# A change to a kernel

A Trainium2 kernel in Tile. Each change is traced through the code before it is run; then its result is given, and at the end why.

## The inputs

From the reference program:

~~~python
kernel_name = 'mk_sandwich_d1_jaxref_r4_36db59'
~~~

The reference program's inputs, by name, type and shape:

~~~text
L0_attn_x: float32 [8, 512, 512]
L0_attn_W_dkv: float32 [512, 128]
L0_attn_b_dkv: float32 [128]
L0_attn_W_dq: float32 [512, 128]
L0_attn_b_dq: float32 [128]
L0_attn_W_uk: float32 [128, 0]
L0_attn_b_uk: float32 [0]
L0_attn_W_uv: float32 [128, 512]
L0_attn_b_uv: float32 [512]
L0_attn_W_uq: float32 [128, 0]
L0_attn_b_uq: float32 [0]
L0_attn_W_qr: float32 [128, 512]
L0_attn_b_qr: float32 [512]
L0_attn_W_kr: float32 [512, 512]
L0_attn_b_kr: float32 [512]
L0_attn_W_o: float32 [512, 512]
L0_attn_b_o: float32 [512]
L0_ffn_SU_ug: float32 [512]
L0_ffn_SU_dp: float32 [2048]
L0_ffn_Wscale_ug: float32 [4096]
L0_ffn_Wscale_dp: float32 [512]
L0_ffn_W_up: float32 [2048, 512]
L0_ffn_W_gate: float32 [2048, 512]
L0_ffn_W_down: float32 [512, 2048]
~~~

## The kernel

This version passes the check below. Parts that the changes do not touch are left out, as marked.

~~~python
import math
from contextlib import ExitStack
import concourse.bass as bass
import concourse.tile as tile
from concourse import mybir
from concourse.bass import ds, ts
from concourse.masks import make_identity
from concourse._compat import with_exitstack
F32 = mybir.dt.float32
BF16 = mybir.dt.bfloat16
I32 = mybir.dt.int32
AF = mybir.ActivationFunctionType
ALU = mybir.AluOpType
AX = mybir.AxisListType
P = 128
NB, S, D = 8, 512, 512
DH, GH = 32, 4
NK = D // P
NT = S // P
INTER = 2048
NI = INTER // P
EPS = 1e-5
QSCALE = 1.0 / math.sqrt(DH)
C_BDKV, C_BDQ, C_BKR, C_BQR = 0, 1, 2, 6
C_SU, C_SUDP, C_WSU, C_WSG, C_BUV, C_END = 10, 14, 30, 46, 62, 66
@with_exitstack
def sandwich_kernel(
    ctx: ExitStack,
# ... lines 29 to 34 left out
    wqr: bass.AP,
    wo: bass.AP,
    b_o: bass.AP,
    ws_dp: bass.AP,
    pvec: bass.AP,
    w_upT: bass.AP,
    w_gateT: bass.AP,
    w_downT: bass.AP,
    had: bass.AP,
    rope: bass.AP,
    out: bass.AP,
):
# ... lines 47 to 53 stand in the diff
    make_identity(nc, ident)
    nhalf = const.tile([P, NT], F32, name="nhalf")
    nc.vector.memset(nhalf, -0.5)
    pv = const.tile([P, C_END], F32, name="pv")
    nc.gpsimd.dma_start(out=pv, in_=pvec)
    h128 = const.tile([P, P], F32, name="h128")
    wsdp_bc = const.tile([P, D], F32, name="wsdp_bc")
    su = const.tile([P, NK, 1], F32, name="su")
    nc.vector.tensor_scalar_mul(su[:, :, 0], pv[:, C_SU : C_SU + NK], 1.0 / math.sqrt(D))
    wsu = const.tile([P, NI], F32, name="wsu")
    nc.vector.tensor_mul(wsu, pv[:, C_WSU : C_WSU + NI], pv[:, C_SUDP : C_SUDP + NI])
# ... lines 65 to 94 stand in the diff
        ps_o = actx.enter_context(tc.tile_pool(name="ps_o", bufs=1, space=PSUM))
        ps_f = actx.enter_context(tc.tile_pool(name="ps_f", bufs=1, space=PSUM))
        rdram = actx.enter_context(
            tc.tile_pool(name="rd", bufs=2, space=bass.MemoryType.DRAM)
        )
        actx.enter_context(tc.manual_schedule())
        xs, xr = {}, {}
        def load_x(b, by=1):
            xs[b] = xpool.tile([P, NT, D], F32, tag="x", name=f"x{b}")
            xv = x[b].rearrange("(c p) d -> p c d", p=P)
# ... lines 105 to 111 stand in the diff
        wdq_sb = wa.tile([P, NK, P], F32, name="wdq_sb")
        wkr_sb = wa.tile([P, NK, D], F32, name="wkr_sb")
        wuv_sb = wa.tile([P, D], F32, name="wuv_sb")
        wqr_sb = wa.tile([P, D], F32, name="wqr_sb")
        wo_sb = wa.tile([P, NK, D], F32, name="wo_sb")
        cs = wa.tile([P, 2, S], F32, name="cs")
        nc.sync.dma_start(out=wdq_sb, in_=wdq.rearrange("(k p) m -> p k m", p=P))
        nc.sync.dma_start(out=wkr_sb, in_=wkr.rearrange("(k p) m -> p k m", p=P))
        nc.sync.dma_start(out=wqr_sb, in_=wqr)
        nc.sync.dma_start(out=cs, in_=rope)
        nc.sync.dma_start(out=wdkv_sb, in_=wdkv.rearrange("(k p) m -> p k m", p=P))
        nc.sync.dma_start(out=wuv_sb, in_=wuv)
        nc.sync.dma_start(out=wo_sb, in_=wo.rearrange("(k p) m -> p k m", p=P))
        nc.sync.dma_start(out=h128, in_=had)
        nc.sync.dma_start(out=wsdp_bc, in_=ws_dp.partition_broadcast(P))
        ident_b = wa.tile([P, P], BF16, name="ident_b")
        nc.vector.tensor_copy(ident_b, ident)
        ones_b = wa.tile([P, P], BF16, name="ones_b")
# ... lines 130 to 139 stand in the diff
            m = wa.tile([P, NT, GH, DH], BF16, name=f"parts{i}")
            nc.vector.memset(m, 0.0)
            parts.append(m)
        swap = [(i + DH // 2) % DH for i in range(DH)]
        xn, xT, cT, qT, kT, vv = {}, {}, {}, {}, {}, {}
        def bank(wide, name):
            if wide:
                return ps_s.tile([P, 2, S], F32, tag="s", name=name)[:, 0, :]
            return ps_f.tile([P, S], F32, tag="f", name=name)
# ... lines 149 to 155 stand in the diff
                    repv[:, k, :], ident, 0.0, pv[:, C_BUV + k : C_BUV + k + 1], ALU.mult, ALU.add
                )
            ps = bank(False, "ps_bo")
            for k in range(NK):
                nc.tensor.matmul(
# ... lines 161 to 167 stand in the diff
                )
            upper_row()
            nc.vector.tensor_scalar_mul(bo3, hi, ident[:, 0:1])
            nc.vector.tensor_sub(lin, lin, hi)
            upper_row()
            nc.vector.scalar_tensor_tensor(bo3, hi, ident[:, 1:2], bo3, ALU.mult, ALU.add)
            nc.vector.tensor_sub(lin, lin, hi)
            nc.vector.scalar_tensor_tensor(bo3, lin, ident[:, 2:3], bo3, ALU.mult, ALU.add)
# ... lines 176 to 203 stand in the diff
        def x_flip(b, t, wide=False):
            if t == 0:
                xT[b] = xt_p.tile([P, NK, S], F32, tag="xT", name=f"xT_{b}")
            ps = bank(wide, f"xt_{b}_{t}").rearrange("p (k q) -> p k q", k=NK)
            for k in range(NK):
                nc.tensor.transpose(ps[:, k, :], xn[b, t][:, ts(k, P)], ident)
            nc.scalar.copy(xT[b][:, :, ts(t, P)], ps)
        def compress(b, what, wide=False):
            w, col = {"ckv": (wdkv_sb, C_BDKV), "cq": (wdq_sb, C_BDQ)}[what]
            ps = bank(wide, f"ps_{what}_{b}")
            for k in range(NK):
                nc.tensor.matmul(
                    ps, lhsT=w[:, k, :], rhs=xT[b][:, k, :], start=(k == 0), stop=(k == NK - 1)
                )
            c = cproj.tile([P, S], F32, tag=what, name=f"{what}_{b}")
            nc.scalar.activation(c, ps, AF.Identity, bias=pv[:, col : col + 1])
            cT[b, what] = c
        def rotate(dst, ps, bias, scale, name):
# ... lines 222 to 228 stand in the diff
                nc.gpsimd.tensor_add(dst, lin, rot)
            turns.append(rest)
        turns = []
        def turn():
            while turns:
                turns.pop(0)()
        def key(b, g, wide=False):
            if g == 0:
                kT[b] = qkv.tile([P, NK, S], F32, tag="kT", name=f"kT_{b}")
            ps = bank(wide, f"ps_k_{b}_{g}")
            for k in range(NK):
                nc.tensor.matmul(
                    ps,
                    lhsT=wkr_sb[:, k, ts(g, P)],
                    rhs=xT[b][:, k, :],
# ... lines 244 to 246 left out
            rotate(kT[b][:, g, :], ps, pv[:, C_BKR + g : C_BKR + g + 1], 1.0, f"k{b}_{g}")
        def query(b, g, wide=False):
            if g == 0:
                qT[b] = qkv.tile([P, NK, S], F32, tag="qT", name=f"qT_{b}")
            ps = bank(wide, f"ps_q_{b}_{g}")
            nc.tensor.matmul(
                ps, lhsT=wqr_sb[:, ts(g, P)], rhs=cT[b, "cq"], start=True, stop=True
            )
            rotate(qT[b][:, g, :], ps, bqs[:, g : g + 1], QSCALE, f"q{b}_{g}")
        def value(b, t, wide=False):
            if t == 0:
                vv[b] = qkv.tile([P, NT, D], F32, tag="v", name=f"v_{b}")
            ps = bank(wide, f"ps_v_{b}_{t}")
            nc.tensor.matmul(
# ... lines 261 to 266 stand in the diff
            b, g = divmod(n, NK)
            if qc == 0:
                nms[n] = sm.tile([P, NT, GH], F32, tag="nm", name=f"nm_{n}")
            sp = [
                ps_s.tile([P, 2, S], F32, tag="s", name=f"s_{n}_{qc}_{h}") for h in range(2)
            ]
            for j in range(GH):
                rows = slice(j * DH, (j + 1) * DH)
                nc.tensor.matmul(
                    sp[j // 2][:, j % 2, :],
                    lhsT=qT[b][rows, g, ts(qc, P)],
                    rhs=kT[b][rows, g, :],
# ... lines 279 to 281 left out
            for h in range(2):
                nc.vector.tensor_reduce(
                    nms[n][:, qc, 2 * h : 2 * h + 2], sp[h], AX.X, ALU.max, negate=True
# ... lines 285 to 291 left out
        def bias_rows(n):
            ps = ps_f.tile([P, NT, P], BF16, tag="f", name=f"ps_b_{n}")
            for qc in range(NT):
                nc.tensor.transpose(
                    ps[:, qc, :], parts[n % 2][:, qc].rearrange("p j r -> p (j r)"), ident_b
                )
            brow[n] = sm.tile([P, NT, P], BF16, tag="brow", name=f"brow_{n}")
            nc.scalar.copy(brow[n], ps)
        def scores_t(n, c):
            b, g = divmod(n, NK)
            sp = [
                ps_s.tile([P, 2, S], F32, tag="s", name=f"t_{n}_{c}_{h}") for h in range(2)
            ]
            for j in range(GH):
                rows = slice(j * DH, (j + 1) * DH)
                nc.tensor.matmul(
                    sp[j // 2][:, j % 2, :],
                    lhsT=ones_b[rows, :],
                    rhs=brow[n][rows].rearrange("p t q -> p (t q)"),
# ... lines 311 to 313 left out
            for j in range(GH):
                rows = slice(j * DH, (j + 1) * DH)
                nc.tensor.matmul(
                    sp[j // 2][:, j % 2, :],
                    lhsT=kT[b][rows, g, ts(c, P)],
                    rhs=qT[b][rows, g, :],
# ... lines 320 to 322 left out
            for h in range(2):
                pt[n, c, h] = pp.tile(
                    [P, 2, S], F32, tag=f"p{c % 2}{h}", name=f"p_{n}_{c}_{h}", bufs=3 - c % 2
# ... lines 326 to 331 left out
        def weigh(n, c):
            b, g = divmod(n, NK)
            if c == 0:
                o_ps[n] = ps_o.tile([P, S], F32, tag="o", name=f"ops_{n}")
# ... lines 336 to 343 left out
            if c == NT - 1:
                o_sb[n] = op.tile([P, S], F32, tag="osb", name=f"osb_{n}")
                nc.scalar.copy(o_sb[n], o_ps[n])
        def sums(n):
            ps = ps_f.tile([P, S], F32, tag="f", name=f"l_{n}")
            for c in (0, 2):
                for j in range(GH):
                    nc.tensor.matmul(
                        ps[j * DH : (j + 1) * DH, :],
                        lhsT=ones_f,
                        rhs=pt[n, c, j // 2][:, j % 2, :],
                        start=c == 0,
# ... lines 356 to 361 stand in the diff
                rows = slice(j * DH, (j + 1) * DH)
                nc.sync.dma_start(out=lc[n][rows, :], in_=rec[n][j * DH : j * DH + 1, :])
        def invert(n):
            rc = sm.tile([P, S // DH], F32, tag="rc", name=f"rc_{n}")
            nc.vector.reciprocal(rc, lc[n])
            rd = rdram.tile([GH, S], F32, tag="rd", name=f"rd_{n}")
            nc.sync.dma_start(out=rd.rearrange("j (c e) -> (j c) e", c=DH), in_=rc)
            for j in range(GH):
                rows = slice(j * DH, (j + 1) * DH)
                nc.sync.dma_start(out=rec[n][rows, :], in_=rd[j].partition_broadcast(DH))
        lc, oT, ys = {}, {}, {}
        def divide(n):
            b, g = divmod(n, NK)
# ... lines 375 to 400 stand in the diff
            ys[b, qc] = y, rs, shift_of(mv, rs, 1, f"y{b}_{qc}")
        def residual(b, qc):
            y, rs, sh = ys.pop((b, qc))
            nc.scalar.activation(y, y, AF.Identity, bias=sh[:, 0:1], scale=rs[:, 0:1])
            nc.gpsimd.tensor_add(y, xr[b, qc], y)
            ys[b, qc] = y
        def store(b, qc):
            nc.sync.dma_start(out=x1d[b][ts(qc, P), :], in_=ys.pop((b, qc)))
        for t in range(NT):
            x_stats(0, t)
        x_shift(0)
        for t in range(NT):
            x_norm(0, t)
# ... lines 414 to 417 left out
        query(0, 0, True)
# ... lines 419 to 421 left out
        for g in range(1, NK):
            key(0, g, True)
            turn()
            query(0, g, True)
            turn()
        for t in range(NT):
            value(0, t, True)
        AHEAD = NT + 2
        for u in range(AHEAD):
            row_max(*divmod(u, NT))
            if u == NT - 1:
                split(0)
        bias_rows(0)
# ... lines 435 to 441 stand in the diff
            0: (x_flip, 1, 1), 2: (value, 0, 2), 4: (x_flip, 1, 2),
            8: (query, 1, 0), 10: (query, 1, 1), 14: (query, 1, 2),
        }
        BEHIND = {
            0: (value, 0, 1), 1: (key, 0, 3), 2: (query, 0, 3), 3: (value, 0, 3),
            4: (x_flip, 1, 3), 5: (compress, 1, "cq"), 6: (key, 1, 0), 7: (out_proj, -1, 0),
            8: (out_proj, -1, 1), 9: (out_proj, -1, 2), 10: (out_proj, -1, 3),
            11: (key, 1, 1), 12: (compress, 1, "ckv"), 13: (value, 1, 0), 14: (key, 1, 2),
            15: (x_flip, 2, 0),
        }
        OUT = {7: 0, 8: 1, 9: 2, 10: 3}
        def piece(table, b, i):
            if b == 0 and table is BEHIND and i == 6:
                out_bias()
            if i in table:
# ... lines 457 to 472 stand in the diff
            if b > 0 and i - 2 in OUT:
                out_shift(b - 1, OUT[i - 2])
            if b > 0 and i - 5 in OUT:
                store(b - 1, OUT[i - 5])
            if b + 2 < NB:
                if i == 4:
                    load_x(b + 2, NT)
                elif 7 <= i < 11:
                    x_stats(b + 2, i - 7)
                elif i == 11:
                    x_shift(b + 2)
        for t in range(NG * NT):
            n, c = divmod(t, NT)
            b, i = divmod(t, NK * NT)
            scores_t(n, c)
            early(b, i)
            turn()
            if c == 0 and n > 1:
                invert(n - 2)
            if c == 3 and n > 1:
                divide(n - 2)
            if t > 0:
                weigh(*divmod(t - 1, NT))
            if c % 2 == 1:
# ... lines 497 to 504 stand in the diff
            if u < NG * NT:
                row_max(*divmod(u, NT))
                if u % NT == NT - 1:
# ... lines 508 to 663 stand in the diff
        np.arange(0, DH, 2, dtype=np.float32) / np.float32(DH)
    )
    f = np.arange(S, dtype=np.float32)[:, None] * inv[None, :].astype(np.float32)
    emb = np.concatenate([f, f], axis=-1).T.astype(np.float64)
    sign = np.where(np.arange(DH) < DH // 2, -1.0, 1.0)[:, None]
    t = np.stack([np.cos(emb), np.sin(emb) * sign], axis=1).astype(np.float32)
    return np.ascontiguousarray(np.tile(t, (P // DH, 1, 1)))
def _hadamard():
    import numpy as np
    h = np.ones((1, 1), np.float32)
    while h.shape[0] < P:
        h = np.block([[h, h], [h, -h]])
    return np.ascontiguousarray(h.astype(np.float32))
def kernel(**inputs):
# ... lines 678 to 681 left out
    at = lambda n: a["L0_attn_" + n]
    ff = lambda n: a["L0_ffn_" + n]
    packed = [at("b_dkv"), at("b_dq"), at("b_kr"), at("b_qr"), ff("SU_ug"), ff("SU_dp"), ff("Wscale_ug"), at("b_uv")]
    given = {
# ... lines 686 to 694 left out
        "pvec": np.concatenate([v.reshape(-1, P) for v in packed]).T,
        "w_upT": ff("W_up").T,
        "w_gateT": ff("W_gate").T,
        "w_downT": ff("W_down").T,
        "had": _hadamard(),
# ... lines 700 to 703 left out
    for name, v in given.items():
        v = np.ascontiguousarray(v)
        arrays[f"in_{name}"] = v
        args.append(
            nc.dram_tensor(f"in_{name}", v.shape, mybir.dt.from_np(v.dtype), kind="ExternalInput").ap()
        )
    args.append(nc.dram_tensor("out_0", (NB, S, D), F32, kind="ExternalOutput").ap())
# ... lines 711 to 714 left out
~~~

## The check

Each version is built for the chip and then run in the instruction-level simulator with its race detector on. The run must end, and the outputs must be finite and agree with the reference within bounds. A version can fail by a data race, a semaphore race, a deadlock, NaN or inf, wrong values, a read of memory that it has not written, or a refusal by the build. The simulator fills memory that was never written with NaN and refuses most reads of bytes that still belong to an earlier tile. Tile gives a tile its slot at its first write; tiles of one tag take their slots in the order in which the code first writes them, while other ready work may be reordered; a deadlock over slots is found when the kernel is built. The race detector takes semaphore waits and drains, with what follows from them, as order. Queue order serves between TensorE's matmuls and transposes, except in the row-tile case below; on another engine it does not order a compute instruction's write after an earlier compute instruction's read, whatever the distance. It also counts as data races, when nothing orders them, two engines on one PSUM bank and 32-partition quadrant, reads included; two matmuls from different row tiles of one tiling mode into one bank and quadrant; and two Pool instructions in which different Q7 cores both read or both write the same 16 partitions, the cores being counted from each operand's start partition. A wait on an engine's compute instruction covers its earlier compute instructions. Most reads of SBUF or PSUM bytes last written under another tensor's name are refused, padding included.

## Change 1, to the kernel above

~~~diff
--- before.py
+++ after.py
@@ -47,7 +47,7 @@
     nc = tc.nc
     PSUM = bass.MemoryType.PSUM
     const = ctx.enter_context(tc.tile_pool(name="const", bufs=1))
-    stat = ctx.enter_context(tc.tile_pool(name="stat", bufs=6))
+    stat = ctx.enter_context(tc.tile_pool(name="stat", bufs=12))
     dram = ctx.enter_context(tc.tile_pool(name="x1", bufs=1, space=bass.MemoryType.DRAM))
     x1d = [dram.tile([S, D], F32, name=f"x1d{b}", tag=f"x1d{b}") for b in range(NB)]
     ident = const.tile([P, P], F32, name="ident")
@@ -65,30 +65,117 @@
     nc.vector.tensor_scalar_mul(wsu, wsu, 1.0 / math.sqrt(INTER))
     bqs = const.tile([P, NK], F32, name="bqs")
     nc.vector.tensor_scalar_mul(bqs, pv[:, C_BQR : C_BQR + NK], QSCALE)
-    def mean_rstd(rows, name):
-        n = len(rows)
-        mv = stat.tile([P, NT, 2], F32, tag="mv", name=f"mv_{name}")
-        for c, row in enumerate(rows):
-            st = stat.tile([P, 6], F32, tag="st", name=f"st_{name}_{c}")
-            nc.vector.bn_stats(out=st, in_=row)
-            nc.vector.bn_aggr(out=mv[:, c, :], in_=st)
+    eps = const.tile([P, NT], F32, name="eps")
+    nc.vector.memset(eps, EPS)
+    zero = const.tile([P, NT], F32, name="zero")
+    nc.vector.memset(zero, 0.0)
+    qkv = ctx.enter_context(tc.tile_pool(name="a_qkv", bufs=2))
+    xpool = ctx.enter_context(tc.tile_pool(name="a_x", bufs=1))
+    xt_p = ctx.enter_context(tc.tile_pool(name="a_xt", bufs=2))
+    def bn(dst, src, name):
+        st = stat.tile([P, 6], F32, tag="st", name=f"st_{name}")
+        nc.vector.bn_stats(out=st, in_=src)
+        nc.vector.bn_aggr(out=dst, in_=st)
+    def inverse_std(mv, n, name):
         rs = stat.tile([P, NT], F32, tag="rs", name=f"rs_{name}")
-        nc.vector.tensor_scalar_add(rs[:, :n], mv[:, :n, 1], EPS)
+        nc.vector.tensor_add(rs[:, :n], mv[:, :n, 1], eps[:, :n])
         nc.gpsimd.tensor_tensor(rs[:, :n], rs[:, :n], nhalf[:, :n], ALU.pow)
-        return mv, rs
-    def normalise(dst, src, mv, rs, c):
-        nc.vector.tensor_scalar(
-            dst, src, mv[:, c, 0:1], rs[:, c : c + 1], ALU.subtract, ALU.mult
+        return rs
+    def shift_of(mv, rs, n, name):
+        sh = stat.tile([P, NT], F32, tag="sh", name=f"sh_{name}")
+        nc.vector.tensor_mul(sh[:, :n], mv[:, :n, 0], rs[:, :n])
+        nc.vector.tensor_sub(sh[:, :n], zero[:, :n], sh[:, :n])
+        return sh
+    NP = NB // 2
+    NH = NI // 2
+    units = [(p, i, w) for p in range(NP) for i in range(NH) for w in "gu"]
+    A11, A12, S3, A22, S1, S2, S4 = range(7)
+    wsrc = {"g": w_gateT, "u": w_upT}
+    wsd, wt = {}, {}
+    wdd = dram.tile([P, NI * D], F32, name="wdd", tag="wdd")
+    def load_unit(p, i, what):
+        u = units.index((p, i, what))
+        pool, tag = (xpool, "x") if u % 3 == 0 else (xt_p, "xT")
+        t = pool.tile([P, NT, D], F32, tag=tag, name=f"w_{p}_{i}_{what}")
+        w = t.rearrange("p t d -> p (t d)").rearrange("p (s k m) -> p s k m", k=2, m=P)
+        wt[p, i, what] = w
+        if p > 0:
+            nc.sync.dma_start(
+                out=w[:, 0:7].rearrange("p s k m -> p (s k m)"), in_=wsd[i, what]
+            )
+            return
+        for h in range(2):
+            nc.sync.dma_start(
+                out=w[:, 2 * h : 2 * h + 2].rearrange("p s k m -> p (s k) m"),
+                in_=wsrc[what][:, ts(i + h * NH, P)].rearrange("(k p) m -> p k m", p=P),
+            )
+    def combine(i, what):
+        w = wt[0, i, what]
+        nc.gpsimd.tensor_add(w[:, S1], w[:, S3], w[:, A22])
+        nc.gpsimd.tensor_sub(w[:, S3], w[:, A11], w[:, S3])
+        nc.gpsimd.tensor_sub(w[:, S2], w[:, S1], w[:, A11])
+        nc.gpsimd.tensor_sub(w[:, S4], w[:, A12], w[:, S2])
+    def keep_unit(i, what):
+        wsd[i, what] = dram.tile([P, 7 * 2 * P], F32, name=f"wsd_{i}_{what}", tag=f"wsd{i}{what}")
+        nc.sync.dma_start(
+            out=wsd[i, what], in_=wt[0, i, what][:, 0:7].rearrange("p s k m -> p (s k m)")
         )
+    rows = [(b, t) for b in range(NB) for t in range(NT)]
+    room = {}
+    xrow, xflat, xb = {}, {}, {}
+    def in_load(j):
+        b, t = rows[j]
+        xrow[j] = room["xin"](f"xin_{b}_{t}")
+        nc.sync.dma_start(out=xrow[j], in_=x1d[b][ts(t, P), :])
+    def in_stats(j):
+        mv = stat.tile([P, NT, 2], F32, tag="mvf", name=f"mvf_{j}")
+        bn(mv[:, 0, :], xrow[j], f"f{j}")
+        xrow[j] = xrow[j], mv, inverse_std(mv, 1, f"f{j}")
+    def in_norm(j):
+        xr_, mv, rs = xrow[j]
+        sh = shift_of(mv, rs, 1, f"f{j}")
+        nc.scalar.activation(xr_, xr_, AF.Identity, bias=sh[:, 0:1], scale=rs[:, 0:1])
+        xrow[j] = xr_
+    def in_flip(j):
+        ps = room["bank"](f"fxt_{j}").rearrange("p (k q) -> p k q", k=NK)
+        for k in range(NK):
+            nc.tensor.transpose(ps[:, k, :], xrow[j][:, ts(k, P)], ident)
+        xflat[j] = room["flat"](f"xflat_{j}")
+        nc.vector.tensor_mul(xflat[j], ps, su.to_broadcast([P, NK, P]))
+    def in_had(j):
+        b, t = rows[j]
+        if t == 0:
+            xb[b] = qkv.tile([P, NK, S], F32, tag=("kT", "qT")[b % 2], name=f"xb_{b}")
+        ps = room["bank"](f"fxh_{j}").rearrange("p (k q) -> p k q", k=NK)
+        nc.tensor.matmul(ps, lhsT=h128, rhs=xflat[j], start=True, stop=True)
+        z, a = room["z"](f"xz_{j}"), room["a"](f"xa_{j}")
+        nc.scalar.copy(z, ps)
+        zv = z.rearrange("p (a t) q -> p a t q", t=2)
+        av = a.rearrange("p (a t) q -> p a t q", t=2)
+        nc.gpsimd.tensor_add(av[:, :, 0, :], zv[:, :, 0, :], zv[:, :, 1, :])
+        nc.gpsimd.tensor_sub(av[:, :, 1, :], zv[:, :, 0, :], zv[:, :, 1, :])
+        d = xb[b][:, :, ts(t, P)]
+        nc.gpsimd.tensor_add(d[:, 0:2, :], a[:, 0:2, :], a[:, 2:4, :])
+        nc.gpsimd.tensor_sub(d[:, 2:4, :], a[:, 0:2, :], a[:, 2:4, :])
+    ops = {}
+    def operand(p, k):
+        b11, b21 = xb[2 * p][:, 0:2], xb[2 * p][:, 2:4]
+        b12, b22 = xb[2 * p + 1][:, 0:2], xb[2 * p + 1][:, 2:4]
+        if k == 0:
+            ops[p] = {"B11": b11, "B21": b21, "B22": b22}
+        o = ops[p]
+        if k % 2 == 0:
+            o["home"] = qkv.tile([P, NT, D], F32, tag="v", name=f"T{k + 1}_{p}")
+        o[f"T{k + 1}"] = o["home"][:, 2 * (k % 2) : 2 * (k % 2) + 2]
+        a, b = [(b12, b11), (b22, o.get("T1")), (b22, b12), (b21, o.get("T2"))][k]
+        nc.vector.tensor_sub(o[f"T{k + 1}"], a, b)
     with ExitStack() as actx:
         wa = actx.enter_context(tc.tile_pool(name="wa", bufs=1))
-        xpool = actx.enter_context(tc.tile_pool(name="a_x", bufs=1))
-        xt_p = actx.enter_context(tc.tile_pool(name="a_xt", bufs=2))
         row = actx.enter_context(tc.tile_pool(name="a_row", bufs=4))
         cproj = actx.enter_context(tc.tile_pool(name="a_c", bufs=1))
-        qkv = actx.enter_context(tc.tile_pool(name="a_qkv", bufs=2))
         rp = actx.enter_context(tc.tile_pool(name="a_rope", bufs=3))
         pp = actx.enter_context(tc.tile_pool(name="a_p", bufs=1))
+        fo = actx.enter_context(tc.tile_pool(name="a_fold", bufs=1))
         op = actx.enter_context(tc.tile_pool(name="a_o", bufs=2))
         sm = actx.enter_context(tc.tile_pool(name="a_sm", bufs=2))
         ps_s = actx.enter_context(tc.tile_pool(name="ps_s", bufs=3, space=PSUM))
@@ -105,7 +192,7 @@
             for c in range(0, NT, by):
                 nc.sync.dma_start(out=xs[b][:, c : c + by, :], in_=xv[:, c : c + by, :])
         def load_row(b, t):
-            xr[b, t] = row.tile([P, D], F32, tag="xr", name=f"xr_{b}_{t}", bufs=3)
+            xr[b, t] = row.tile([P, D], F32, tag="xr", name=f"xr_{b}_{t}", bufs=2)
             nc.sync.dma_start(out=xr[b, t], in_=x[b, ts(t, P), :])
         load_x(0)
         wdkv_sb = wa.tile([P, NK, P], F32, name="wdkv_sb")
@@ -130,10 +217,6 @@
         nc.vector.memset(ones_b, 1.0)
         ones_f = wa.tile([P, DH], F32, name="ones_f")
         nc.vector.memset(ones_f, 1.0)
-        eps = wa.tile([P, NT], F32, name="eps")
-        nc.vector.memset(eps, EPS)
-        zero = wa.tile([P, NT], F32, name="zero")
-        nc.vector.memset(zero, 0.0)
         bo3 = wa.tile([P, D], BF16, name="bo3")
         parts = []
         for i in range(2):
@@ -149,7 +232,7 @@
         def out_bias():
             lin = rp.tile([P, S], F32, tag="lin", name="bo_in")
             nc.sync.dma_start(out=lin, in_=b_o.partition_broadcast(P))
-            rep = rp.tile([P, S], F32, tag="rot", name="buv_rep")
+            rep = rp.tile([P, S], F32, tag="rot", name="buv_rep", bufs=2)
             repv = rep.rearrange("p (k q) -> p k q", k=NK)
             for k in range(NK):
                 nc.vector.tensor_scalar(
@@ -161,7 +244,7 @@
                     ps, lhsT=repv[:, k, :], rhs=wo_sb[:, k, :], start=(k == 0), stop=(k == NK - 1)
                 )
             nc.vector.tensor_add(lin, ps, lin)
-            hi = rp.tile([P, S], F32, tag="rot", name="bo_hi")
+            hi = rp.tile([P, S], F32, tag="rot", name="bo_hi", bufs=2)
             def upper_row():
                 nc.vector.tensor_single_scalar(
                     hi.bitcast(I32), lin.bitcast(I32), -65536, op=ALU.bitwise_and
@@ -176,28 +259,16 @@
         stats = {}
         def x_stats(b, t):
             if t == 0:
-                stats[b] = [stat.tile([P, NT, 2], F32, tag="mvx", name=f"mvx_{b}")]
-            st = stat.tile([P, 6], F32, tag="st", name=f"st_x{b}_{t}")
-            nc.vector.bn_stats(out=st, in_=xs[b][:, t, :])
-            nc.vector.bn_aggr(out=stats[b][0][:, t, :], in_=st)
+                stats[b] = stat.tile([P, NT, 2], F32, tag="mvx", name=f"mvx_{b}")
+            bn(stats[b][:, t, :], xs[b][:, t, :], f"x{b}_{t}")
             if t == NT - 1:
-                stats[b] = scale_shift(stats[b][0], NT, f"x{b}")
-        def scale_shift(mv, n, name):
-            rs = stat.tile([P, NT], F32, tag="rsx", name=f"rsx_{name}")
-            nc.vector.tensor_add(rs[:, :n], mv[:, :n, 1], eps[:, :n])
-            nc.gpsimd.tensor_tensor(rs[:, :n], rs[:, :n], nhalf[:, :n], ALU.pow)
-            return mv, rs
-        def shift_of(mv, rs, n, name):
-            sh = stat.tile([P, NT], F32, tag="shx", name=f"shx_{name}")
-            nc.vector.tensor_mul(sh[:, :n], mv[:, :n, 0], rs[:, :n])
-            nc.vector.tensor_sub(sh[:, :n], zero[:, :n], sh[:, :n])
-            return sh
+                stats[b] = stats[b], inverse_std(stats[b], NT, f"x{b}")
         def x_shift(b):
             mv, rs = stats[b]
             stats[b] = rs, shift_of(mv, rs, NT, f"x{b}")
         def x_norm(b, t):
             rs, sh = stats[b]
-            xn[b, t] = row.tile([P, D], F32, tag="xn", name=f"xn_{b}_{t}")
+            xn[b, t] = row.tile([P, D], F32, tag="xn", name=f"xn_{b}_{t}", bufs=3)
             nc.scalar.activation(
                 xn[b, t], xs[b][:, t, :], AF.Identity, bias=sh[:, t : t + 1], scale=rs[:, t : t + 1]
             )
@@ -222,7 +293,7 @@
             lin = rp.tile([P, S], F32, tag="lin", name=f"lin_{name}")
             nc.scalar.activation(lin, ps, AF.Identity, bias=bias, scale=scale)
             def rest():
-                rot = rp.tile([P, S], F32, tag="rot", name=f"rot_{name}")
+                rot = rp.tile([P, S], F32, tag="rot", name=f"rot_{name}", bufs=2)
                 nc.vector.stream_shuffle(rot, lin, swap)
                 nc.gpsimd.tensor_mul(lin, lin, cs[:, 0, :])
                 nc.gpsimd.tensor_mul(rot, rot, cs[:, 1, :])
@@ -261,6 +332,40 @@
                 ps, lhsT=cT[b, "ckv"][:, ts(t, P)], rhs=wuv_sb, start=True, stop=True
             )
             nc.scalar.copy(vv[b][:, t, :], ps)
+        NF = D // 16
+        folds = []
+        def fold_load(n):
+            w = fo.tile([P, NI, NF], F32, tag="w", name=f"fw_{n}")
+            nc.sync.dma_start(
+                out=w, in_=w_downT[:, ts(n, NF)].rearrange("(c p) m -> p c m", p=P)
+            )
+            folds.append((n, w))
+        def fold(n):
+            _, w = folds.pop(0)
+            ps = bank(False, f"fd_{n}").rearrange("p (c m) -> p c m", c=NI)
+            nc.tensor.matmul(ps, lhsT=h128, rhs=w, start=True, stop=True)
+            z = fo.tile([P, NI, NF], F32, tag="z", name=f"fz_{n}")
+            a = fo.tile([P, NI, NF], F32, tag="a", name=f"fa_{n}")
+            nc.scalar.copy(z, ps)
+            def level(src, dst, h):
+                sv = src.rearrange("p (a t b) n -> p a t (b n)", t=2, b=h)
+                dv = dst.rearrange("p (a t b) n -> p a t (b n)", t=2, b=h)
+                nc.vector.tensor_add(dv[:, :, 0, :], sv[:, :, 0, :], sv[:, :, 1, :])
+                nc.vector.tensor_sub(dv[:, :, 1, :], sv[:, :, 0, :], sv[:, :, 1, :])
+            def keep():
+                nc.sync.dma_start(
+                    out=wdd.rearrange("p (c m) -> p c m", c=NI)[:, :, ts(n, NF)], in_=w
+                )
+            levels.extend(
+                [
+                    lambda: level(z, a, 1),
+                    lambda: level(a, z, 2),
+                    lambda: level(z, a, 4),
+                    lambda: level(a, w, 8),
+                    keep,
+                ]
+            )
+        levels = []
         brow, nms, pt, o_ps, o_sb, rec = {}, {}, {}, {}, {}, {}
         NG = NB * NK
         def row_max(n, qc):
@@ -356,6 +461,9 @@
                         stop=c == 2,
                     )
             rec[n] = op.tile([P, S], F32, tag="rec", name=f"rec_{n}")
+            if n == NG - 1:
+                nc.vector.reciprocal(rec[n], ps)
+                return
             nc.scalar.copy(rec[n], ps)
             lc[n] = sm.tile([P, S // DH], F32, tag="lc", name=f"lc_{n}")
             for j in range(GH):
@@ -375,26 +483,28 @@
             if g == 0:
                 oT[b] = op.tile([P, NK, S], F32, tag="oT", name=f"oT_{b}", bufs=1)
             nc.vector.tensor_mul(oT[b][:, g, :], o_sb[n], rec[n])
-        def out_proj(b, qc, wide=False):
-            ps = bank(wide, f"ps_y_{b}_{qc}")
-            nc.tensor.matmul(ps, lhsT=ones_b, rhs=bo3, start=True, stop=False)
+        def out_part(ps, b, qc, k):
+            if k == 0:
+                nc.tensor.matmul(ps, lhsT=ones_b, rhs=bo3, start=True, stop=False)
+            nc.tensor.matmul(
+                ps,
+                lhsT=oT[b][:, k, ts(qc, P)],
+                rhs=wo_sb[:, k, :],
+                start=False,
+                stop=(k == NK - 1),
+            )
+        def out_copy(ps, b, qc):
+            ys[b, qc] = row.tile([P, D], F32, tag="y", name=f"y_{b}_{qc}")
+            nc.scalar.copy(ys[b, qc], ps)
+        def out_proj(b, qc):
+            ps = bank(False, f"ps_y_{b}_{qc}")
             for k in range(NK):
-                nc.tensor.matmul(
-                    ps,
-                    lhsT=oT[b][:, k, ts(qc, P)],
-                    rhs=wo_sb[:, k, :],
-                    start=False,
-                    stop=(k == NK - 1),
-                )
-            y = row.tile([P, D], F32, tag="y", name=f"y_{b}_{qc}")
-            nc.scalar.copy(y, ps)
-            ys[b, qc] = y
+                out_part(ps, b, qc, k)
+            out_copy(ps, b, qc)
         def out_stats(b, qc):
-            st = stat.tile([P, 6], F32, tag="st", name=f"st_y{b}_{qc}")
             mv = stat.tile([P, NT, 2], F32, tag="mvy", name=f"mvy_{b}_{qc}")
-            nc.vector.bn_stats(out=st, in_=ys[b, qc])
-            nc.vector.bn_aggr(out=mv[:, 0, :], in_=st)
-            ys[b, qc] = ys[b, qc], scale_shift(mv, 1, f"y{b}_{qc}")
+            bn(mv[:, 0, :], ys[b, qc], f"y{b}_{qc}")
+            ys[b, qc] = ys[b, qc], (mv, inverse_std(mv, 1, f"y{b}_{qc}"))
             load_row(b, qc)
         def out_shift(b, qc):
             y, (mv, rs) = ys[b, qc]
@@ -435,7 +545,7 @@
         for t in range(NT):
             x_stats(1, t)
         x_shift(1)
-        for t in range(NT):
+        for t in range(NT - 1):
             x_norm(1, t)
         x_flip(1, 0)
         BETWEEN = {
@@ -457,16 +567,43 @@
                 fn, d, what = table[i]
                 if (b > 0 if d < 1 else b + d < NB):
                     fn(b + d, what)
+            if table is BETWEEN and i in (6, 12):
+                fold(2 * b + (i == 12))
+            if b == NB - 1 and (i, table is BEHIND) in ENTRY:
+                enter(*ENTRY[i, table is BEHIND])
+        places = [
+            (0, False), (4, False), (4, True), (5, True), (6, True), (8, False), (10, False),
+            (11, True), (12, True), (13, True), (14, False), (14, True), (15, True),
+        ]
+        ENTRY = {place: divmod(s, 2) for s, place in enumerate(places)}
+        room["xin"] = lambda name: row.tile([P, D], F32, tag="xn", name=name, bufs=3)
+        room["flat"] = lambda name: rp.tile([P, S], F32, tag="lin", name=name).rearrange(
+            "p (k q) -> p k q", k=NK
+        )
+        room["a"] = room["flat"]
+        room["z"] = lambda name: rp.tile([P, S], F32, tag="rot", name=name, bufs=2).rearrange(
+            "p (k q) -> p k q", k=NK
+        )
+        room["bank"] = lambda name: bank(False, name)
+        def enter(j, had):
+            if had:
+                in_had(j)
+                return
+            in_flip(j)
+            if j + 3 < 2 * NT:
+                in_load(j + 3)
+            if j + 1 < 2 * NT:
+                in_norm(j + 1)
+            if j + 2 < 2 * NT:
+                in_stats(j + 2)
         def early(b, i):
             if b > 0 and i - 3 in OUT:
                 residual(b - 1, OUT[i - 3])
             if b + 2 < NB:
-                if i == 12:
-                    x_norm(b + 2, 0)
-                    x_norm(b + 2, 1)
-                elif i == 13:
-                    x_norm(b + 2, 2)
-                    x_norm(b + 2, 3)
+                if 12 <= i < 15:
+                    x_norm(b + 2, i - 12)
+            if i == 1 and 0 < b + 1 < NB:
+                x_norm(b + 1, 3)
         def later(b, i):
             if b > 0 and i - 1 in OUT:
                 out_stats(b - 1, OUT[i - 1])
@@ -497,8 +634,9 @@
                 add_up(n, c)
             if c == 1 and n > 0:
                 sums(n - 1)
-            elif c == NT - 1 and n + 1 < NG:
-                bias_rows(n + 1)
+            elif c == NT - 1:
+                if n + 1 < NG:
+                    bias_rows(n + 1)
             else:
                 piece(BETWEEN, b, i)
             u = t + AHEAD
@@ -508,156 +646,208 @@
                     split(u // NT)
             turn()
             later(b, i)
+            if levels:
+                levels.pop(0)()
+            if i in (2, 8):
+                fold_load(2 * b + (i == 8))
+            if b == NB - 2 and i == 13:
+                for j in range(3):
+                    in_load(j)
+            elif b == NB - 2 and i == 14:
+                in_stats(0)
+            elif b == NB - 2 and i == 15:
+                in_norm(0)
+                in_stats(1)
+            elif b == NB - 1 and 2 <= i < 5:
+                load_unit(*units[i - 2])
+            elif b == NB - 1 and i == 8:
+                combine(*units[0][1:])
             piece(BEHIND, b, i)
+            if n == NG - 1 and c == 2:
+                invert(NG - 2)
         weigh(NG - 1, NT - 1)
+        b = NB - 1
+        last = [
+            ps_s.tile([P, 2, S], F32, tag="s", name=f"ps_y_{b}_{h}") for h in range(2)
+        ]
+        last = [last[qc // 2][:, qc % 2, :] for qc in range(NT)]
+        while levels:
+            levels.pop(0)()
+        for k in range(2):
+            for qc in range(NT):
+                out_part(last[qc], b, qc, k)
         sums(NG - 1)
-        invert(NG - 2)
-        invert(NG - 1)
+        in_had(6)
         divide(NG - 2)
         divide(NG - 1)
+        for k in range(2, NK):
+            for qc in range(NT):
+                out_part(last[qc], b, qc, k)
+            if k == 2:
+                in_flip(7)
+                in_had(7)
+        for k in range(4):
+            operand(0, k)
         for qc in range(NT):
-            out_proj(NB - 1, qc, True)
-            out_stats(NB - 1, qc)
-            if qc > 0:
-                out_shift(NB - 1, qc - 1)
-                residual(NB - 1, qc - 1)
-                store(NB - 1, qc - 1)
-        out_shift(NB - 1, NT - 1)
-        residual(NB - 1, NT - 1)
-        store(NB - 1, NT - 1)
-    fw = ctx.enter_context(tc.tile_pool(name="fw", bufs=1, reuse_waits="tile"))
-    fx = ctx.enter_context(tc.tile_pool(name="fx", bufs=3, reuse_waits="tile"))
-    fs = ctx.enter_context(tc.tile_pool(name="fs", bufs=2, reuse_waits="tile"))
-    fold_p = ctx.enter_context(tc.tile_pool(name="f_fold", bufs=1, reuse_waits="tile"))
-    ps_u = ctx.enter_context(tc.tile_pool(name="ps_u", bufs=4, space=PSUM))
-    ps_y = ctx.enter_context(tc.tile_pool(name="ps_y", bufs=1, space=PSUM))
-    w_up = fw.tile([P, NK, INTER], F32, name="w_up")
-    w_gate = fw.tile([P, NK, INTER], F32, name="w_gate")
+            out_copy(last[qc], b, qc)
+            out_stats(b, qc)
+        for qc in range(NT):
+            out_shift(b, qc)
+            residual(b, qc)
+            store(b, qc)
+    fctx = ctx.enter_context(ExitStack())
+    fctx.enter_context(tc.manual_schedule())
+    fw = fctx.enter_context(tc.tile_pool(name="fw", bufs=1, reuse_waits="tile"))
+    fs = fctx.enter_context(tc.tile_pool(name="fs", bufs=1, reuse_waits="tile"))
+    ps_u = fctx.enter_context(tc.tile_pool(name="ps_u", bufs=4, space=PSUM, reuse_waits="tile"))
+    ps_y = fctx.enter_context(tc.tile_pool(name="ps_y", bufs=1, space=PSUM, reuse_waits="tile"))
+    def ubank(name):
+        return ps_u.tile([P, S], F32, tag="u", name=name)
     wd = fw.tile([P, NI, D], F32, name="wd")
-    NC = 256
-    fxs = {}
-    def load_x1(b):
-        fxs[b] = fx.tile([P, NT, D], F32, tag="x1", name=f"x1_{b}")
-        nc.sync.dma_start(out=fxs[b], in_=x1d[b].rearrange("(c p) d -> p c d", p=P))
-    def load_w(j):
-        for w, src in ((w_gate, w_gateT), (w_up, w_upT)):
-            nc.sync.dma_start(
-                out=w[:, :, ts(j, NC)],
-                in_=src[:, ts(j, NC)].rearrange("(k p) i -> p k i", p=P),
+    nc.sync.dma_start(out=wd.rearrange("p c m -> p (c m)"), in_=wdd)
+    room["xin"] = lambda name: fs.tile([P, D], F32, tag="xin", name=name, bufs=3)
+    room["flat"] = lambda name: fs.tile([P, NK, P], F32, tag="xflat", name=name)
+    room["z"] = lambda name: fs.tile([P, NK, P], F32, tag="xz", name=name)
+    room["a"] = lambda name: fs.tile([P, NK, P], F32, tag="xa", name=name)
+    room["bank"] = ubank
+    def product(p, i, what, n, slot, b):
+        w, rhs = wt[p, i, what], ops[p][b]
+        ps = ubank(f"{what}{n}_{p}_{i}")
+        for k in range(2):
+            nc.tensor.matmul(
+                ps, lhsT=w[:, slot, k, :], rhs=rhs[:, k, :], start=k == 0, stop=k == 1
             )
-    NF = 128
-    load_x1(0)
-    load_w(0)
-    for n in range(D // NF):
-        nc.sync.dma_start(
-            out=wd[:, :, ts(n, NF)],
-            in_=w_downT[:, ts(n, NF)].rearrange("(c p) m -> p c m", p=P),
-        )
-    for j in range(1, INTER // NC):
-        load_w(j)
-    load_x1(1)
-    def fold_in(w, j, name):
-        cols = ts(j, NC)
-        z = fold_p.tile([P, NK, NC], F32, tag="z", name=f"z_{name}_{j}")
-        a = fold_p.tile([P, NK, NC], F32, tag="a", name=f"a_{name}_{j}")
-        for half in range(2):
-            rows = slice(half * 2, half * 2 + 2)
-            ps = ps_u.tile([P, 2, NC], F32, tag="u", name=f"fi_{name}_{j}_{half}")
-            nc.tensor.matmul(ps, lhsT=h128, rhs=w[:, rows, cols], start=True, stop=True)
-            nc.scalar.copy(z[:, rows, :], ps)
-        zv = z.rearrange("p (a t) n -> p a t n", t=2)
-        av = a.rearrange("p (a t) n -> p a t n", t=2)
-        nc.vector.tensor_add(av[:, :, 0, :], zv[:, :, 0, :], zv[:, :, 1, :])
-        nc.gpsimd.tensor_sub(av[:, :, 1, :], zv[:, :, 0, :], zv[:, :, 1, :])
-        nc.vector.tensor_add(w[:, 0:2, cols], a[:, 0:2, :], a[:, 2:4, :])
-        nc.gpsimd.tensor_sub(w[:, 2:4, cols], a[:, 0:2, :], a[:, 2:4, :])
-    def fold_down(n):
-        cols = ts(n, NF)
-        z = fold_p.tile([P, NI, NF], F32, tag="dz", name=f"dz_{n}")
-        a = fold_p.tile([P, NI, NF], F32, tag="da", name=f"da_{n}")
-        for q in range(4):
-            rows = slice(q * 4, q * 4 + 4)
-            ps = ps_u.tile([P, 4, NF], F32, tag="u", name=f"fd_{n}_{q}")
-            nc.tensor.matmul(ps, lhsT=h128, rhs=wd[:, rows, cols], start=True, stop=True)
-            nc.scalar.copy(z[:, rows, :], ps)
-        src, dst = z, a
-        for h in (1, 2, 4):
-            sv = src.rearrange("p (a t b) n -> p a t (b n)", t=2, b=h)
-            dv = dst.rearrange("p (a t b) n -> p a t (b n)", t=2, b=h)
-            nc.vector.tensor_add(dv[:, :, 0, :], sv[:, :, 0, :], sv[:, :, 1, :])
-            nc.vector.tensor_sub(dv[:, :, 1, :], sv[:, :, 0, :], sv[:, :, 1, :])
-            src, dst = dst, src
-        nc.vector.tensor_add(wd[:, 0:8, cols], src[:, 0:8, :], src[:, 8:16, :])
-        nc.vector.tensor_sub(wd[:, 8:16, cols], src[:, 0:8, :], src[:, 8:16, :])
-    def ffn_in(b):
-        mv, rs = mean_rstd([fxs[b][:, t, :] for t in range(NT)], f"f{b}")
-        xT = fs.tile([P, NK, S], F32, tag="xT", name=f"fxT_{b}")
-        for t in range(NT):
-            xn = fs.tile([P, D], F32, tag="xn", name=f"fxn_{b}_{t}")
-            normalise(xn, fxs[b][:, t, :], mv, rs, t)
-            ps = ps_u.tile([P, NK, P], F32, tag="u", name=f"fxt_{b}_{t}")
-            for k in range(NK):
-                nc.tensor.transpose(ps[:, k, :], xn[:, ts(k, P)], ident)
-            nc.vector.tensor_mul(xT[:, :, ts(t, P)], ps, su.to_broadcast([P, NK, P]))
-        return xT
-    def up_gate(b, i, xT):
-        pu = ps_u.tile([P, S], F32, tag="u", name=f"pu_{b}_{i}")
-        pg = ps_u.tile([P, S], F32, tag="u", name=f"pg_{b}_{i}")
-        for ps, w in ((pg, w_gate), (pu, w_up)):
-            for k in range(NK):
-                nc.tensor.matmul(
-                    ps, lhsT=w[:, k, ts(i, P)], rhs=xT[:, k, :], start=(k == 0), stop=(k == NK - 1)
-                )
-        wsg = pv[:, C_WSG + i : C_WSG + i + 1]
-        sig = fs.tile([P, S], F32, tag="sig", name=f"sig_{b}_{i}")
-        nc.scalar.activation(sig, pg, AF.Sigmoid, scale=wsg)
-        nc.vector.scalar_tensor_tensor(sig, pg, wsg, sig, ALU.mult, ALU.mult)
-        g = fs.tile([P, S], F32, tag="g", name=f"g_{b}_{i}", bufs=8)
-        nc.vector.scalar_tensor_tensor(g, pu, wsu[:, i : i + 1], sig, ALU.mult, ALU.mult)
-        return g
-    def down(i, g, ys):
+        return ps
+    gs = {}
+    waiting = {b: [] for b in range(NB)}
+    free = list(range(20))
+    turn_of = [0]
+    def seven(p, i, what, filler):
+        def temp(n):
+            return fs.tile([P, S], F32, tag=n, name=f"{n}{what}_{p}_{i}")
+        def use(c, b, half):
+            f = i + half * NH
+            if what == "g":
+                wsg = pv[:, C_WSG + f : C_WSG + f + 1]
+                s = fs.tile([P, S], F32, tag="sig", name=f"s_{b}_{f}", bufs=5)
+                nc.scalar.activation(s, c, AF.Sigmoid, scale=wsg)
+                nc.vector.scalar_tensor_tensor(s, c, wsg, s, ALU.mult, ALU.mult)
+                gs[b, f] = s
+            else:
+                home = free.pop(0)
+                g = fs.tile([P, S], F32, tag=f"g{home}", name=f"g_{b}_{f}")
+                nc.vector.scalar_tensor_tensor(
+                    g, c, wsu[:, f : f + 1], gs.pop((b, f)), ALU.mult, ALU.mult
+                )
+                waiting[b].append((f, g, home))
+        bA, bB = 2 * p, 2 * p + 1
+        m1, m5 = temp("m1"), temp("m5")
+        c11, u2, c12, u3, c22 = (temp(n) for n in ("c11", "u2", "c12", "u3", "c22"))
+        nc.scalar.copy(m1, product(p, i, what, 1, A11, "B11"))
+        nc.vector.tensor_add(c11, product(p, i, what, 2, A12, "B21"), m1)
+        nc.vector.tensor_add(u2, product(p, i, what, 6, S2, "T2"), m1)
+        use(c11, bA, 0)
+        nc.scalar.copy(m5, product(p, i, what, 5, S1, "T1"))
+        nc.vector.tensor_add(u3, product(p, i, what, 7, S3, "T3"), u2)
+        nc.gpsimd.tensor_add(c22, u3, m5)
+        nc.vector.tensor_add(c12, product(p, i, what, 3, S4, "B22"), u2)
+        nc.gpsimd.tensor_add(c12, c12, m5)
+        filler()
+        nc.vector.tensor_add(u3, product(p, i, what, 4, A22, "T4"), u3)
+        use(c22, bB, 1)
+        use(c12, bB, 0)
+        use(u3, bA, 1)
+    psy = {}
+    ends = []
+    def down():
+        b = turn_of[0]
+        if b == NB or not waiting[b]:
+            return
+        f, g, home = waiting[b].pop(0)
+        if b not in psy:
+            psy[b] = 0, [
+                ps_y.tile([P, D], F32, tag=f"y{t}", name=f"psy_{b}_{t}") for t in range(NT)
+            ]
+        n, ys_ = psy[b]
         for t in range(NT):
             nc.tensor.matmul(
-                ys[t], lhsT=g[:, ts(t, P)], rhs=wd[:, i, :], start=(i == 0), stop=(i == NI - 1)
+                ys_[t], lhsT=g[:, ts(t, P)], rhs=wd[:, f, :], start=n == 0, stop=n == NI - 1
             )
-    def finish(b, ys):
+        free.append(home)
+        psy[b] = n + 1, ys_
+        if n == NI - 1:
+            turn_of[0] += 1
+            finish(b, ys_)
+    def finish(b, ps):
+        y = [fs.tile([P, D], F32, tag=f"fy{t}", name=f"fy_{b}_{t}") for t in range(NT)]
         for t in range(NT):
-            y = fs.tile([P, D], F32, tag="y", name=f"fy_{b}_{t}")
-            nc.vector.tensor_mul(y, ys[t], wsdp_bc)
-            mv, rs = mean_rstd([y], f"o{b}_{t}")
-            normalise(y, y, mv, rs, 0)
-            nc.gpsimd.tensor_add(y, fxs[b][:, t, :], y)
-            nc.sync.dma_start(out=out[b, ts(t, P), :], in_=y)
-    nxt = ffn_in(0)
-    fold_in(w_gate, 0, "g")
-    fold_in(w_up, 0, "u")
-    for n in range(D // NF):
-        fold_down(n)
-    pending = []
-    psy = {}
-    def catch_up(lag):
-        while len(pending) > lag:
-            pi, pg_, pb = pending.pop(0)
-            if pi == 0:
-                psy[pb] = [
-                    ps_y.tile([P, D], F32, tag=f"y{t}", name=f"psy_{pb}_{t}") for t in range(NT)
-                ]
-            down(pi, pg_, psy[pb])
-            if pi == NI - 1:
-                finish(pb, psy.pop(pb))
-    for b in range(NB):
-        xT = nxt
-        for i in range(NI):
-            if b == 0 and i % 2 == 0 and i + 2 < NI:
-                fold_in(w_gate, i // 2 + 1, "g")
-                fold_in(w_up, i // 2 + 1, "u")
-            pending.append((i, up_gate(b, i, xT), b))
-            catch_up(6 if b == 0 and i < 7 else 1)
-            if i == 2 and b + 2 < NB:
-                load_x1(b + 2)
-            if i == NI // 2 and b + 1 < NB:
-                nxt = ffn_in(b + 1)
-    catch_up(0)
+            nc.vector.tensor_mul(y[t], ps[t], wsdp_bc)
+        def norms():
+            mv = stat.tile([P, NT, 2], F32, tag="mvo", name=f"mvo_{b}", bufs=2)
+            r = []
+            for t in range(NT):
+                r.append(fs.tile([P, D], F32, tag=f"xres{t}", name=f"xres_{b}_{t}"))
+                nc.sync.dma_start(out=r[t], in_=x1d[b][ts(t, P), :])
+                bn(mv[:, t, :], y[t], f"o{b}_{t}")
+            rs = inverse_std(mv, NT, f"o{b}")
+            def close():
+                sh = shift_of(mv, rs, NT, f"o{b}")
+                for t in range(NT):
+                    nc.scalar.activation(
+                        y[t], y[t], AF.Identity, bias=sh[:, t : t + 1], scale=rs[:, t : t + 1]
+                    )
+                    nc.gpsimd.tensor_add(y[t], r[t], y[t])
+                    nc.sync.dma_start(out=out[b, ts(t, P), :], in_=y[t])
+            ends.append(close)
+        ends.append(norms)
+    def proceed():
+        if ends:
+            ends.pop(0)()
+    CUTS = [0, 1, 2, 3, 5, 6, 8, 9, 10, 11, 12, 13, 14, 15, 16, 16, 16]
+    first = 2 * NT
+    for j in range(first, first + 3):
+        in_load(j)
+    in_stats(first)
+    in_norm(first)
+    in_stats(first + 1)
+    for u, (p, i, what) in enumerate(units):
+        slot = u % (2 * NH)
+        last = slot == 2 * NH - 1
+        if 1 <= u and u + 2 < len(units):
+            load_unit(*units[u + 2])
+        if p == 0 and u + 1 < 2 * NH:
+            combine(*units[u + 1][1:])
+        def filler():
+            down()
+            proceed()
+            if p + 1 < NP:
+                for s in range(CUTS[slot], CUTS[slot + 1]):
+                    j = 2 * NT * (p + 1) + s // 2
+                    if s % 2 == 0:
+                        in_flip(j)
+                        if j + 3 < len(rows):
+                            in_load(j + 3)
+                        if j + 1 < len(rows):
+                            in_norm(j + 1)
+                        if j + 2 < len(rows):
+                            in_stats(j + 2)
+                    else:
+                        in_had(j)
+                if last:
+                    operand(p + 1, 0)
+                    operand(p + 1, 1)
+        seven(p, i, what, filler)
+        if p == 0:
+            keep_unit(i, what)
+        if last and p + 1 < NP:
+            operand(p + 1, 2)
+            operand(p + 1, 3)
+        down()
+    while turn_of[0] < NB:
+        down()
+        proceed()
+    while ends:
+        proceed()
 def _rope_table():
     import numpy as np
     inv = np.float32(1.0) / np.float32(10000.0) ** (
~~~

### Trace

1. Hunks in order.
- `stat` goes from 6 to 12 bufs.
- `eps` and `zero` move to `const`; `qkv`, `xpool`, `xt_p` move to the outer context. New helpers appear for unit loads, combination, input rows and operands, with DRAM tiles `wdd` and `wsd_*`.
- New pool `fo` (`a_fold`, bufs=1). Tag `xr` drops to 2 bufs, `rot` to 2, `xn` to 3.
- `fold_load`, `fold` and `levels` use tags `w`, `z`, `a` of `fo`, and PSUM tag `f`.
- `sums` gets an early return for the last head group. `out_proj` is split into parts.
- The main loop gets folds in `piece`, entry steps, new `x_norm` places, unit loads, and a new tail.
- The FFN is rewritten as seven products per block pair, with 4 banks of `u` and 4 of `y`.

2. PSUM count. The attention phase has `ps_s` 3 x 2 banks, `ps_o` 1 and `ps_f` 1, so 8. The FFN has 4 + 4 = 8. `fold` writes NI*NF = 16*32 = 512 fp32, one whole bank. The tail's two `last` tiles take two of the three `s` slots. No bank is overcommitted.

3. Tag `xn`, now 3 bufs. Before the loop, xn(1,0..2) are written and `x_flip(1, 0)` reads the first. In b=0, `early` at i=1 writes xn(1,3), which takes the slot of xn(1,0), already flipped. At i=12, 13, 14 come xn(2,0..2), needing xn(1,1), (1,2), (1,3), flipped at i=0, 4 and 4. `x_flip(2,0)` stands at i=15. The single `x` buffer is rewritten by `load_x(b + 2, NT)` at i=4, after the i=1 read. The rotation closes.

4. Last block, entries. At b=6, i=13, three `in_load` calls take `xn` slots whose rows were flipped by i=4. At b=7, `in_flip(0)` at i=0 precedes `in_load(3)`. The 13 places give s=0..12, ending with flip 6; the tail does had 6, flip 7, had 7. `in_norm(7)` comes with `enter(6)`. The indices are complete.

5. Do the unit loads at b=7 overwrite live data? Units 0, 1, 2 go to tags `x`, `xT`, `xT` at i=2, 3, 4. Unit 1 takes xT_6's slot. Unit 2 takes xT_7's, whose last reader is `key(7, 3)` from BEHIND at i=1. `x` held batch 7, last read by `x_norm(7,3)` at b=6. No later reader remains. xb_0 takes kT_6's slot at i=4 of b=7, after the last scores of block 6.

6. Fold pipeline, tag `w`. The tile is `w = fo.tile([P, NI, NF], F32, tag="w", ...)` in a pool of bufs=1, with no override, so there is one slot. Who holds it, and until when? The users of fw_n are the load DMA, the matmul in `fold`, `level(a, w, 8)` which writes it, and `keep`, which sends it to `wdd`. The last two are deferred in `levels`. Run b=0:
- i=2: `fold_load(0)` gives fw_0 the slot.
- i=6: c=2, so the branch is `piece(BETWEEN, 0, 6)`, and `if table is BETWEEN and i in (6, 12)` calls `fold(0)`. `levels` now has 5 entries. Later in this trip `if levels: levels.pop(0)()` runs level 1.
- i=7: level 2.
- i=8: level 4 (z to a). Then `if i in (2, 8): fold_load(2 * b + (i == 8))` creates fw_1 and issues its DMA on `nc.sync`.
- i=9: `level(a, w, 8)` writes fw_0.
- i=10: `keep` reads fw_0 through `nc.sync.dma_start`.

7. Is anything able to retire fw_0 before i=8? `folds.pop(0)` only drops a list entry; the closures still name the same tile. The pops take one entry per trip, with only one drain point in the loop, and the `while levels` drain is in the tail. So three of five entries have gone when fw_1 is first written. fw_0 still has a pending write and a pending read.

8. Could the schedule reorder its way out? A tile gets its slot at the first write, and fw_1's first write needs the release of fw_0, which depends on all its accessors, the `keep` DMA included. The section is under `tc.manual_schedule()`, so the written order stands. On SP, fw_1's load comes before `keep`. A DMA's wait is made on the issuing sequencer before dispatch, as the Trainium skill's "DMA: Bandwidth & Descriptors" states, so the load's wait stops SP and `keep` cannot be issued. The cycle is load(fw_1) → release(fw_0) → keep(fw_0) → SP order → load(fw_1). It is a slot cycle and does not depend on timing.

9. Does the second fold of the block do the same? `fold(1)` at i=12 pops at 12, 13, 14, 15, and `keep` falls at i=0 of b=1. The next load is at i=2. That half closes; z and a are also free by i=12, since the last level of fold 0 is at i=9. Only the i=8 load is early.

10. Would the arithmetic of the fold stand otherwise? Levels with h=1, 2, 4, 8 over NI=16 chunks are the 16-point Hadamard, joined to `h128`. The result lands in `w`, and `keep` stores columns `ts(n, NF)` for n=0..15, covering D=512. Each instruction is legal: the copy leaves PSUM through ScalarE, and the levels are SBUF only.

11. FFN products. With T1=B12-B11, T2=B22-T1, T3=B22-B12, T4=B21-T2 and S1=A21+A22, S2=S1-A11, S3=A11-A21, S4=A12-S2, `load_unit` puts A11, A12 (k 0..1, 2..3 of row block i) in slots 0, 1 and A21, A22 in 2, 3. c11=M1+M2; u2=M1+M6; u3=u2+M7; c22=u3+M5; c12=u2+M5+M3; c21=u3-M4, written as plus with T4 = B21-T2, the opposite sign of T2-B21. This agrees. `combine` computes S1 before overwriting slot 2 with S3.

12. FFN slots. `sig` has 5 bufs: a "g" unit makes four, and the matching "u" unit consumes them before the next "g". GpSimd reads only SBUF in `c22` and `c12`. Nothing there is met before step 8.

13. Weighing. The fold slot cycle is at b=0, i=8, certain on every schedule that keeps the written order, and is found while building, before any data exist. No other fault was found ahead of it. The remaining doubt is whether manual scheduling could let the slot wait be deferred past `keep`; nothing printed shows it. The forecast is a deadlock over the single `w` slot of `a_fold`.

Verdict before the run: it deadlocks (chance of passing: 7 in 100).

### Result

The version deadlocked.

~~~text
DeadlockException: Deadlock detected!
Tile fw_1_828 (needed by I-829, InstDMACopy from kernel.py::339) is waiting for a slot of tag 'w' of pool 'a_fold' (bufs=1); all of that tag's slots are held by fw_0_526.
If the tiles on a line above must be live at the same time, raise bufs= for their tag or give some of them another tag.
  line 901, in kernel: with tile.TileContext(nc) as tc:
~~~

## Trying a fix

Steps 6 to 8 found it: fw_1_828, first written by the load I-829 issued at i=8, waits for the single `w` slot (bufs=1) held by fw_0_526 until its `keep` at i=10. Loading at i=10, after that pop, needs no extra space.

~~~diff
--- before.py
+++ after.py
@@ -649,6 +649,6 @@
             if levels:
                 levels.pop(0)()
-            if i in (2, 8):
-                fold_load(2 * b + (i == 8))
+            if i in (2, 10):
+                fold_load(2 * b + (i == 10))
             if b == NB - 2 and i == 13:
                 for j in range(3):
~~~

At i=10 the pop issues `keep` of the even fold before the odd load, so SP waits only for work already issued. The odd fold still follows at i=12, and its `keep` at the next block's i=0 precedes the load at i=2. No tile or buffer is added. The remaining risk is a second fault in the rewritten tail or FFN that the build had not reached. Chance of passing: 82 in 100.

The patched version passed the check.

The run confirms that moving the odd load to i=10 removes the cycle under the check; it was not run on a chip. The patch cures the fault: `keep` is now written before that load. It gives up two trips of lead, since the load stands two trips before `fold(1)` instead of four. A second buffer for `w` would keep that lead for 2048 more bytes per partition; no run tried it.

## Why change 1 failed

The rule: a tile gets its slot at its first write, and that write needs the release of the slot's holder, which depends on all its accessors, so a slot's next first write has to come after every access that its holder still awaits. Before the change `fold_down` worked in place in `wd`, which held the whole of `w_downT`, and ran all its levels in one call, so no access to a rotating `w` tile was deferred past the next load.

On a chip. The build stops while the instructions are being ordered, so no program exists and nothing reaches a chip.

The trace in hindsight. The forecast was right. Steps 6 and 7 decided it by counting the pops, and step 9 cleared the other half of the block. Step 8 rested partly on a reading of the builder, that `tc.manual_schedule()` keeps the written order; the message is consistent with it. The message names the load and the slot holder but not `keep`, so the SP part of the cycle is likely, not shown. The trace named no second fault, and the patched version showed none.

To carry over. When work on a tile of a rotating tag is deferred and the written order is kept, find the tile's last deferred access. Check that the first write of the tile that takes over its slot, which with bufs=1 is the next tile of the tag, is written after that access, for every place in the block.
